# A change to a kernel

A Trainium2 kernel in raw Bass. Each change is traced through the code before it is run; then its result is given, and at the end why.

## The inputs

From the reference program:

~~~python
kernel_name = 'mk_decoder_preln_d1_seqx_r8_d90bc3'
~~~

The reference program's inputs, by name, type and shape:

~~~text
x: float32 [64, 64, 128]
ctx_1024: float32 [64, 64, 128]
L0_attn_W_DQ: float32 [128, 32]
L0_attn_b_DQ: float32 [32]
L0_attn_W_UQ: float32 [32, 1024]
L0_attn_b_UQ: float32 [1024]
L0_attn_W_DKV: float32 [128, 32]
L0_attn_b_DKV: float32 [32]
L0_attn_W_UK: float32 [32, 1024]
L0_attn_b_UK: float32 [1024]
L0_attn_W_UV: float32 [32, 1024]
L0_attn_b_UV: float32 [1024]
L0_attn_W_QR: float32 [32, 256]
L0_attn_b_QR: float32 [256]
L0_attn_W_KR: float32 [128, 32]
L0_attn_b_KR: float32 [32]
L0_attn_W_O: float32 [1024, 128]
L0_attn_b_O: float32 [128]
L0_xattn_Wg: float32 [128, 8]
L0_xattn_bg: float32 [8]
L0_xattn_W1: float32 [8, 128, 512]
L0_xattn_b1: float32 [8, 512]
L0_xattn_W2: float32 [8, 512, 128]
L0_xattn_b2: float32 [8, 128]
L0_ffn_gate_w: float32 [32, 128]
L0_ffn_gate_bias: float32 [32]
L0_ffn_w_gate: float32 [32, 64, 128]
L0_ffn_w_up: float32 [32, 64, 128]
L0_ffn_w_down: float32 [32, 128, 64]
L0_ffn_sh_gate: float32 [128, 128]
L0_ffn_sh_up: float32 [128, 128]
L0_ffn_sh_down: float32 [128, 128]
~~~

## The kernel

This version passes the check below. Parts that the changes do not touch are left out, as marked.

~~~python
import math
from contextlib import ExitStack
import concourse.bass as bass
from concourse import mybir
F32 = mybir.dt.float32
F32R = mybir.dt.float32r
U32 = mybir.dt.uint32
I32 = mybir.dt.int32
ALU = mybir.AluOpType
ACT = mybir.ActivationFunctionType
AX = mybir.AxisListType
ds = bass.ds
P = 128
T, D = 4096, 128
NT = T // P
ST = 512
NS = T // ST
TPS = ST // P
S = 64
SPT = P // S
H, DK, DC, DR = 8, 128, 32, 32
QR = DC + 1
KV = DC + DR
# ... lines 24 to 26 left out
FB = F1 // P
NC1 = E1 * FB
NBK = (2 * T + E1 * (ST - 1)) // ST
# ... lines 30 to 32 left out
NC2 = NP2 + 1
GR, GE, TOPG = 8, 4, 4
NG = NC2 // 4 * 3 + 1
NP = 6
# ... lines 37 to 55 left out
LAG1, NB1, WB, XB, BB = 4, 6, 3, 3, 6
LAG2, RB2, CB2, TB2 = 3, 4, 11, 6
BEHIND, EARLY = 8, 5
SC = 4
BG = 2
# ... lines 61 to 88 left out
def decoder_kernel(nc, x, ctx_in, W_DQ, b_DQ, W_UQ, b_UQ, W_DKV, b_DKV, W_UK, b_UK, W_UV, b_UV, W_QR, b_QR,
# ... lines 90 to 97 left out
    x_v, out_v, ctx_v = tiles(x), tiles(out), tiles(ctx_in)
    xs = nc.dram_tensor("x_sorted", (NBK * ST, D), F32, kind="Internal").ap()
    ys = nc.dram_tensor("y_sorted", (NBK * ST, D), F32, kind="Internal").ap()
    cs = nc.dram_tensor("c_rows", (NS, E2, ST), F32, kind="Internal").ap()
    xs_v, ys_v = (z.rearrange("(b p t) d -> b p t d", p=P, t=TPS) for z in (xs, ys))
    with ExitStack() as stack:
# ... lines 104 to 106 left out
        bank = [stack.enter_context(nc.psum_tensor(f"bank{i}", [P, 512], F32)) for i in range(4)]
        score_banks = stack.enter_context(nc.psum_tensor("score_banks", [P, 2, 512], F32))
        bank += [score_banks[:, i, :] for i in range(2)]
        pair_banks = stack.enter_context(nc.psum_tensor("pair_banks", [P, 2, 512], F32))
        bank += [pair_banks[:, i, :] for i in range(2)]
        x_all = sb("x_all", [P, NT, D])
        bT = sb("bT", [P, E1, FB + 1])
# ... lines 114 to 116 left out
        before = sb("before", [P, GR, GR])
# ... lines 118 to 126 left out
        ebi = sb("ebi", [P, NBK], I32)
        wraw = sb("wraw", [P, WB, 2, F1])
        bcur = sb("bcur", [P, BB, FB + 1])
        with ExitStack() as outer:
# ... lines 131 to 149 left out
            blk = sb("blk", [P, NBK])
            cmp8 = sb("cmp8", [P, E1, E1])
            fold = sb("fold", [P, NT, 4])
            cmpb = sb("cmpb", [P, NBK, E1])
            nblk, nexc, ninc, nbase = (sb(n, [P, E1]) for n in ("nblk", "nexc", "ninc", "nbase"))
            ebf = sb("ebf", [P, NBK])
# ... lines 156 to 158 left out
            ctxb = a("ctxb", [P, NS, TPS, P])
            cxT = a("cxT", [P, 2, 2, ST])
# ... lines 161 to 179 left out
            xnh, xnl = (a(n, [P, ST], F32R) for n in ("xnh", "xnl"))
            cq = a("cq", [KR, 2, ST])
            kvS = a("kvS", [2 * KV, 2, ST], F32R)
            ckvD = a("ckvD", [DC, 2, TPS * SPT, 2, S])
            kst = a("kst", [KR, 2, HP, ST])
# ... lines 185 to 192 left out
        bcb = allocator(late)("bcb", [P, NP2, ST])
        with ExitStack() as st:
# ... lines 195 to 197 left out
            xh, xl = (a(n, [P, 2, ST], F32R) for n in ("xh", "xl"))
            h1h, h1l = (a(n, [P, NB1, ST], F32R) for n in ("h1h", "h1l"))
            yT = a("yT", [P, 2, ST])
            ysb = a("ysb", [P, 2, TPS, D])
        with ExitStack() as st:
            a = allocator(st)
            Gh, Gl = (a(n, [P, NC2, P], F32R) for n in ("Gh", "Gl"))
            Uh, Ul = (a(n, [P, NC2, P], F32R) for n in ("Uh", "Ul"))
            Dn = a("Dn", [P, NC2, P])
            yg = a("yg", [P, 2, TPS, 2, D])
            fxh, fxl = (a(n, [P, 2 * ST], F32R) for n in ("fxh", "fxl"))
# ... lines 209 to 211 left out
            r_s = a("r_s", [P, RB2, ST])
            rc_s = a("rc_s", [P, CB2, ST])
            t_s = a("t_s", [P, TB2, ST])
            accS = a("accS", [P, ST])
# ... lines 216 to 218 left out
            xTt = a("xTt", [P, ST])
            scores = a("scores", [P, TPS, E2])
            sb_s, msk, rep = (a(n, [P, TPS, E2]) for n in ("sb_s", "msk", "rep"))
            pairs = a("pairs", [P, TPS * GR, 6])
            gsc = a("gsc", [P, TPS, GR])
            gtop = a("gtop", [P, TPS, 8])
            grep = a("grep", [P, TPS, GR])
# ... lines 226 to 231 stand in the diff
            return bank[4 if j == 0 else 7]
        def sem(name):
            return stack.enter_context(nc.semaphore(name))
        s_small, s_heads, s_split = (sem(n) for n in ("small_in", "heads_in", "split_in"))
# ... lines 236 to 244 left out
        s_y = [sem(f"sorted_out{i}") for i in range(2)]
# ... lines 246 to 264 left out
        B = {n: sem("f1_" + n) for n in (
            "xT_ps xh xl up r hl dn yT yt_ps ysb w1h w1l w2h w2l").split()}
        F = {n: sem("f2_" + n) for n in (
            "up gate act rc t dn accS tp x2 cmb1 cmb bst pstat prstd pnb pxn pxT_ps fxh xT fxl lg lgS back sc cw c_ps cT "
# ... lines 269 to 271 left out
        s_out = sem("out_done")
        N_SMALL, N_BIAS = 16 * 7, 16 * 6
        N_CONSTS = 9
        def f2_dst(g):
            if g < NG - 1:
                hi, lo = ((Gh, Gl), (Uh, Ul), (Dn, None))[g // 4]
                c = g % 4 * 4
                return [(hi[:, c:c + 4, :], lo[:, c:c + 4, :] if lo is not None else None, slice(0, 4))]
            return [(hi[:, NP2:NC2, :], lo[:, NP2:NC2, :] if lo is not None else None, slice(n, n + 1))
                    for n, (hi, lo) in enumerate(((Gh, Gl), (Uh, Ul), (Dn, None)))]
# ... lines 282 to 289 left out
        def _(sp):
            def load_x(part):
                t = (slice(0, 8), slice(8, 16), slice(16, NT))[part]
                sp.dma_start(x_all[:, t, :], x_v[:, t, :]).then_inc(s_xin[part], 16)
            def load_ctx(i):
                sp.dma_start(ctxb[:, i, :, :], ctx_v[:, i * TPS:(i + 1) * TPS, :]).then_inc(s_ctx[i // 2], 16)
            for dst, w in ((wq_a, W_UQ), (wk_a, W_UK), (wv_a, W_UV)):
                sp.dma_start(dst[0:DC, :, :], w.rearrange("c (h k) -> c h k", h=H)).then_inc(s_heads, 16)
            load_x(0)
            sp.dma_start(wqr_a[0:DC, :, :], W_QR.rearrange("c (h r) -> c h r", h=H)).then_inc(s_rope, 16)
            sp.dma_start(wqr_a[DC:QR, :, :], b_QR.rearrange("(o h r) -> o h r", o=1, h=H)).then_inc(s_rope, 16)
# ... lines 301 to 303 left out
            for dst, src in ((wg_a[:, 0:E1], Wg), (brow[:, :], row(bg)), (gbrow[:, :], row(gate_bias)),
                             (b1f[:, :], b1.rearrange("e (b p) -> (e b) p", p=P)), (gwf[:, :], gate_w),
                             (b2r[:, :], b2), (bo_row[:, :], row(b_O))):
                sp.dma_start(dst, src).then_inc(s_small, 16)
            load_x(2)
            sp.dma_start(wo_a[:, :, :], W_O.rearrange("(h k) d -> k h d", h=H)).then_inc(s_wo, 16)
            for i in range(4, NS):
                load_ctx(i)
            sp.wait_ge(s_ctx[NQ - 1], 32)
            sp.wait_ge(s_zsrc, 1)
            sp.dma_start(xs_v.rearrange("b p t d -> p b (t d)"),
                         wraw[:, WB - 1, 0, :].unsqueeze(1).to_broadcast([P, NBK, F1])).then_inc(s_zero, 16)
            sp.wait_ge(s_eb, 1)
            def load_raw(g):
                if g == NG - 1:
                    for n, sh in enumerate((sh_gate, sh_up, sh_down)):
                        sp.dma_start(f2_raw(g)[:, n, :], sh).then_inc(s_late, 16)
                    return
                w, e = (w_gate, w_up, w_down)[g // 4], slice(g % 4 * 8, g % 4 * 8 + 8)
# ... lines 323 to 326 left out
                sp.dma_start(dst, src).then_inc(s_late, 16)
            def load_expert(b):
                if b == WB - 1:
                    sp.wait_ge(s_zero, 16)
                if b >= WB:
                    sp.wait_ge(B["w1l"], b - WB + 1)
                    sp.wait_ge(B["w2l"], b - WB + 1)
                if b >= BB:
                    sp.wait_ge(B["yT"], b - BB + 1)
                e = sp.value_load(ebi[0:1, b:b + 1], min_val=0, max_val=E1 - 1)
                sp.dma_start(wraw[:, b % WB, 0, :].unsqueeze(1),
                             W1[ds(e, 1), :, :].rearrange("e d f -> d e f")).then_inc(s_w[b % WB], 16)
                sp.dma_start(wraw[:, b % WB, 1, :].rearrange("p (c d) -> p c d", c=FB).unsqueeze(1),
                             W2[ds(e, 1), :, :].rearrange("e (c p) d -> p e c d", p=P)).then_inc(s_w[b % WB], 16)
                sp.dma_start(bcur[:, b % BB, :].unsqueeze(1), bT[:, ds(e, 1), :]).then_inc(s_w[b % WB], 16)
            def load_sorted(b):
                if b >= XB:
# ... lines 344 to 351 stand in the diff
                sp.wait_ge(s_sc[i], NT // SC * 32)
            for b in range(XB):
                load_sorted(b)
            for b in range(NBK):
                if b + XB < NBK:
                    load_sorted(b + XB)
                if b + WB < NBK:
                    load_expert(b + WB)
                if b >= 2:
                    store_sorted(b - 2)
                if 4 <= b < 4 + NG:
                    load_raw(b - 4)
# ... lines 364 to 371 stand in the diff
                    sp.dma_start(cs[j][:, t * P:(t + 1) * P], cT[t * E2:(t + 1) * E2, :]).then_inc(s_cs, 16)
                sp.wait_ge(s_cs, 16 * TPS * (j + 1))
                rows = cs[j].rearrange("(k q) t -> q k t", q=2)
                for g in range(NBG):
                    at = slice(g * BG, (g + 1) * BG)
                    if j >= 1:
                        sp.wait_ge(F["t"], (j - 1) * NC2 + g * BG + 12)
                    before_it = j * NBG // 4 + g // 4
                    if before_it >= 1:
                        sp.wait_ge(s_bc[g % 4], 32 * before_it)
                    for q in range(2):
                        sp.dma_start(bcb[q * I2:(q + 1) * I2, at, :],
                                     rows[q:q + 1, at, :].to_broadcast([I2, BG, ST])).then_inc(s_bc[g % 4], 16)
            spread_c(0)
            for j in range(1, NS):
                if j >= 2:
                    store_out(j - 2)
# ... lines 389 to 395 stand in the diff
            def split(high, low, src):
                ch.done(pool.tensor_scalar(high, src, 1.0, 0.0, ALU.mult, ALU.add))
                return pool.tensor_tensor(low, src, high.bitcast(F32), ALU.subtract)
            ch.done(pool.memset(ident[:, :], 0.0))
            pool.affine_select(out=ident[:, :], in_=ident[:, :], compare_op=ALU.not_equal, fill=1.0, base=0,
# ... lines 401 to 412 left out
            def rstd1(part):
                pool.wait_ge(s_stat, part + 1)
                t = slice(*PARTS[part])
# ... lines 416 to 432 left out
            pool.iota(thr[:, :], pattern=[[ST, E1]], base=0, channel_multiplier=0,
                      allow_small_or_imprecise_dtypes=True).then_inc(s_consts, 1)
            pool.iota(blk[:, :], pattern=[[1, NBK]], base=0, channel_multiplier=0,
# ... lines 436 to 440 left out
            def normalise_p(n):
                pool.wait_ge(A["rden"], n + 1)
                at = sm[:, n % NP, :].rearrange("p (h t) -> p h t", h=H)
                pool.tensor_tensor(at, at, rden[:, n % NP, :, :].to_broadcast([P, H, S]), ALU.mult)\
                    .then_inc(A["p"], 1)
            def rstd_pair(m):
                pool.wait_ge(A["eps"], m // 2 + 1)
                at = mva[:, (m - 1) % 8:(m - 1) % 8 + 2, 1]
                pool.tensor_tensor(at, at, mhalf[:, 0:2], ALU.pow).then_inc(A["rstd"], 1)
# ... lines 450 to 457 left out
            def router1_positions():
                pool.wait_ge(s_cnt, 1)
                pool.wait_ge(s_base, 1)
                ch.done(pool.tensor_tensor(pa[:, :, :], pa[:, :, :], nbase[:, :].unsqueeze(2).to_broadcast([P, E1, NT]),
                                           ALU.add))
                for c, chosen in enumerate((pick, pick2)):
                    ch.done(pool.tensor_tensor(chosen[:, :, :], pa[:, :, :].rearrange("p e t -> p t e"),
                                               chosen[:, :, :], ALU.mult))
                    ch.done(pool.tensor_tensor(fold[:, :, :], chosen[:, :, 0:4], chosen[:, :, 4:8], ALU.add))
                    ch.done(pool.tensor_tensor(fold[:, :, 0:2], fold[:, :, 0:2], fold[:, :, 2:4], ALU.add))
                    ch.done(pool.tensor_tensor(posf[:, :, c:c + 1], fold[:, :, 0:1], fold[:, :, 1:2], ALU.add))
                pool.tensor_copy(posi[:, :, :], posf[:, :, :]).then_inc(s_pos, 1)
            def add_out_bias(m):
                pool.wait_ge(A["xn"], m + 1)
                xr = x_all[:, m * TPS:(m + 1) * TPS, :]
                pool.tensor_tensor(xr, xr, obb[:, :].unsqueeze(1).to_broadcast([P, TPS, D]), ALU.add).then_inc(A["xo"], 1)
# ... lines 474 to 490 left out
            def w_high(b, part):
                if part == 0:
                    pool.wait_ge(s_w[b % WB], 48 * (b // WB + 1))
                if part == 0 and b >= 2:
                    pool.wait_ge(B["up"], FB * (b - 1))
                if part == 1 and b >= 2:
                    pool.wait_ge(B["dn"], FB * (b - 1))
                pool.tensor_scalar((W1h, W2h)[part][:, b % 2, :], wraw[:, b % WB, part, :], 1.0, 0.0, ALU.mult,
                                   ALU.add).then_inc(B[("w1h", "w2h")[part]], 1)
# ... lines 500 to 509 left out
                w1_low(b)
                w_high(b, 1)
                w2_low(b)
            for b in range(2, NBK):
                w_high(b, 0)
# ... lines 515 to 521 stand in the diff
                    pool.wait_ge(F["cmb"], TPS + 2 * (j - 2))
                for c in range(2):
                    pool.indirect_dma_start(
                        out=yg[:, j % 2, t, c, :], out_offset=None, in_=ys,
                        in_offset=bass.IndirectOffsetOnAxis(ap=posi[:, j * TPS + t, c:c + 1], axis=0))\
                        .then_inc(s_yg0[t] if j == 0 else s_yg[j % 2][t // 2], 16)
            def rstd(j):
                pool.wait_ge(F["pstat"], j + 1)
                pool.tensor_tensor(mvp[:, :, 1], mvp[:, :, 1], meps[:, :], ALU.add).then_inc(F["prstd"], 1)
                pool.wait_ge(F["prstd"], 2 * j + 1)
                pool.tensor_tensor(mvp[:, :, 1], mvp[:, :, 1], mhalf[:, 0:TPS], ALU.pow).then_inc(F["prstd"], 1)
            def combine(j, h):
                pool.wait_ge(s_yg[j % 2][h], 64 * ((j + 1) // 2))
                t = slice(j * TPS + 2 * h, j * TPS + 2 * h + 2)
                for c in range(2):
                    for u in (2 * h, 2 * h + 1):
                        ch.done(pool.tensor_scalar(yg[:, j % 2, u, c, :], yg[:, j % 2, u, c, :],
                                                   wts[:, j * TPS + u, c:c + 1], 0.0, ALU.mult, ALU.add))
                    ins = pool.tensor_tensor(x_all[:, t, :], x_all[:, t, :], yg[:, j % 2, 2 * h:2 * h + 2, c, :], ALU.add)
# ... lines 541 to 552 left out
            for i in range(NS):
                for p in range(NC2):
# ... lines 555 to 557 left out
                    if i + 2 < NS and p % 2 == 0 and p < 8:
                        gather(i + 2, p // 2)
                    if i + 2 < NS and p in (8, 9):
                        combine(i + 2, p - 8)
        @block.scalar
        def _(act):
            def copy(dst, src):
                return act.activation(dst, src, ACT.Copy)
# ... lines 566 to 573 left out
            copy(warm[:, :], ident[:, 0:1])
# ... lines 575 to 577 left out
            copy(hq[:, :, 0:QR], heads[0]).then_inc(s_hqk, 1)
            act.wait_ge(s_hps, 3)
            act.wait_ge(s_consts, 2)
            copy(hv[:, :, :], heads[2][:, :, 0:DC])
            copy(hvb[:, :, 0:1], heads[2][:, :, DC:QR]).then_inc(s_hv, 1)
            def absorbed():
                act.wait_ge(s_gps, 1)
                copy(GA[:, :, :, :].rearrange("p k j c -> p j k c"),
                     bank[3][:, :].rearrange("p (j k c) -> p j k c", j=2, k=HP)).then_inc(s_G, 1)
                copy(kb[:, :], bank[4][:, 0:HP]).then_inc(s_G, 1)
            def spread_rows():
                act.wait_ge(s_rows, 1)
                copy(bgb[:, :], bank[0][:, 48:48 + E1]).then_inc(s_rowsS, 1)
                copy(gbias[:, :], bank[0][:, 64:64 + E2])
                copy(bT[:, :, 0:FB], bank[0][:, 0:NC1].rearrange("p (e c) -> p e c", c=FB))
                copy(bT[:, :, FB:FB + 1], bank[0][:, 192:192 + E1].unsqueeze(2))
                copy(gwT[:, :], bank[0][:, 128:128 + E2]).then_inc(s_rowsS, 1)
            def logits_out(q):
                act.wait_ge(s_lg1, q + 1)
                copy(lgT[:, q, :], bank[0][:, 0:2 * P]).then_inc(s_lgT, 1)
            def out_absorbed():
                act.wait_ge(s_ops, 1)
                copy(Nov[:, :, :], bank[5][:, 0:2 * D].rearrange("p (k d) -> p k d", k=2))
                copy(obz[:, :], bank[5][:, 2 * D:3 * D]).then_inc(s_N, 1)
            def out_bias():
                act.wait_ge(s_ops, 2)
                copy(obb[:, :], bank[0][:, 3 * D:4 * D]).then_inc(s_N, 1)
            def normalise1(m, t):
                if m >= 2 and t == 0:
                    act.wait_ge(A["xT"], m - 1)
                at = m * TPS + t
                for part, (first, _) in enumerate(PARTS):
                    if at == first:
                        act.wait_ge(s_rstd1, part + 1)
                ins = act.activation(xn[:, m % 2, t, :], x_all[:, at, :], ACT.Identity, bias=nm1[:, at:at + 1],
                                     scale=mv1[:, at, 1:2])
                if t == TPS - 1:
                    ins.then_inc(A["xn"], 1)
            def head(name, m, part):
# ... lines 617 to 619 left out
                if name == "xh":
# ... lines 621 to 623 left out
                    copy(xnh[:, :], bank[1][:, :]).then_inc(A["xh"], 1)
# ... lines 625 to 643 left out
                if name == "vh":
# ... lines 645 to 650 left out
                    for j in range(2):
                        at = slice(j * S, (j + 1) * S)
                        ins = copy(vf[at, q, :, j, :], vp[at, :, :])
                    ins.then_inc(A["vh"], 1)
            def exponent(n):
                act.wait_ge(A["sm"], n + 1)
                at = sm[:, n % NP, :]
                act.activation(at, at, ACT.Exp, scale=SM_SCALE).then_inc(A["exp"], 1)
            def transposed_p(n):
# ... lines 660 to 662 left out
                copy(ph[:, :], bank[6][:, :]).then_inc(A["ph"], 1)
            def values(n):
# ... lines 665 to 667 left out
                copy(uS[:, :, :], bank[7][:, 0:2 * P].rearrange("p (k t) -> p k t", t=P)).then_inc(A["uh"], 1)
# ... lines 669 to 688 left out
                    act.wait_ge(s_shift, 1)
                    act.activation(second[:, :, :], second[:, :, :], ACT.Exp).then_inc(s_exp1, 1)
            def sorted_high(b):
                act.wait_ge(B["xT_ps"], b + 1)
                if b >= 2:
# ... lines 694 to 703 stand in the diff
                if c == 2 and b + 1 < NBK:
                    sorted_high(b + 1)
                if c == 2 and 0 <= b - 2 < NBK:
                    y_tokens(b - 2)
                if n >= NCB:
# ... lines 709 to 712 left out
                if n >= NB1:
                    act.wait_ge(B["dn"], n - NB1 + 1)
                bias = bcur[:, b % BB, c:c + 1]
                act.activation(h1h[:, n % NB1, :], gate_bank1(n)[:, :], ACT.Relu, bias=bias)
                act.activation(gate_bank1(n)[:, :], gate_bank1(n)[:, :], ACT.Relu, bias=bias).then_inc(B["r"], 1)
            def normalise(j):
# ... lines 719 to 721 left out
                for t in range(2 if j == 0 else 0, TPS):
                    ins = act.activation(xnp[:, t, :], x_all[:, j * TPS + t, :], ACT.Identity, bias=nb[:, t, :],
                                         scale=mvp[:, t, 1:2])
                ins.then_inc(F["pxn"], 1)
            def prep_x(j):
                act.wait_ge(F["pxT_ps"], j + 1)
                copy(fxh[:, (j % 2) * ST:(j % 2 + 1) * ST], bank[7][:, :]).then_inc(F["fxh"], 1)
                if j >= 1:
                    copy(xTt[:, :], bank[7][:, :]).then_inc(F["xT"], 1)
            def prep_lg(j):
                act.wait_ge(F["lg"], j + 1)
                copy(lgS[:, :], logit_bank(j)[:, 0:P]).then_inc(F["lgS"], 1)
# ... lines 734 to 736 left out
                               ACT.Sigmoid).then_inc(F["sc"], 1)
            def prep_c(j):
                act.wait_ge(F["c_ps"], j + 1)
                if j >= 1:
# ... lines 741 to 750 stand in the diff
                    ins = copy(hi, f2_bank(g)[:, part, :])
                ins.then_inc(s_f2h, 1)
            act.activation(warm[:, :], one[:, :], ACT.Sigmoid)
            normalise(0)
# ... lines 755 to 765 left out
            for i in range(NS):
                for p in range(NC2):
                    n = i * NC2 + p
                    if i >= 1 and p == SLOTS["accS"]:
# ... lines 770 to 783 left out
            acc_out(NS - 1)
        @block.vector
        def _(dve):
            tt, ts = dve.tensor_tensor, dve.tensor_scalar
# ... lines 788 to 793 left out
            def statistics(first, last):
                for t in range(first, last):
                    ins = dve.bn_stats(st6[:, t, :], x_all[:, t, :])
# ... lines 797 to 800 left out
            def variance_eps(part):
                t = slice(*PARTS[part])
                ts(mv1[:, t, 1], mv1[:, t, 1], EPS, None, ALU.add).then_inc(s_stat, 1)
            def negated_mean1(part):
                dve.wait_ge(s_pow, part + 1)
                t = slice(*PARTS[part])
# ... lines 807 to 822 left out
            def keys_low():
                dve.wait_ge(s_G, 1)
                tt(GB[0:KV, :, :, :].rearrange("p k j c -> p j k c"),
                   bank[3][0:KV, :].rearrange("p (j k c) -> p j k c", j=2, k=HP),
                   GA[0:KV, :, :, :].rearrange("p k j c -> p j k c").bitcast(F32), ALU.subtract).then_inc(s_gb, 1)
            def out_bias():
                dve.wait_ge(s_small, N_SMALL)
                dve.wait_ge(s_N, 1)
                tt(obz[0:1, :], obz[0:1, :], bo_row[:, :], ALU.add).then_inc(s_orow, 1)
# ... lines 832 to 846 left out
            def reach_top(dst, values, top):
                ch.done(dve.tensor_reduce(top[:, :, :], values, AX.X, ALU.max))
                ch.done(tt(dst[:, :, :], values, top[:, :, :].to_broadcast([P, NT, E1]), ALU.is_equal))
            def first_key(dst, k):
                ch.done(tt(dst[:, :, :], dst[:, :, :], rev_b, ALU.mult))
                ch.done(dve.tensor_reduce(k[:, :, :], dst[:, :, :], AX.X, ALU.max))
            def only_first(dst, k):
                ch.done(tt(dst[:, :, :], dst[:, :, :], k[:, :, :].to_broadcast([P, NT, E1]), ALU.is_equal))
            counts = bank[0][:, NT * E1:2 * NT * E1]
            within = bank[0][:, 0:NT * E1]
            def router1_pick():
                dve.wait_ge(s_rowsS, 1)
                dve.wait_ge(s_consts, N_CONSTS)
                for half in range(2):
                    dve.wait_ge(s_back, half + 1)
                    t = slice(half * NT // 2, (half + 1) * NT // 2)
                    tt(lgt[:, t, :], pair_banks[:, half, :].rearrange("p (t c) -> p t c", c=DC)[:, :, 0:E1],
                       bgb[:, :].unsqueeze(1).to_broadcast([P, NT // 2, E1]), ALU.add).then_inc(s_lgt, 1)
# ... lines 865 to 871 left out
            def router1_picked():
                first_key(pick2, key)
                only_first(pick2, key)
                tt(lgt[:, :, :], pick[:, :, :], pick2[:, :, :], ALU.add).then_inc(s_picked, 1)
                tt(second[:, :, :], second[:, :, :], best[:, :, :], ALU.subtract).then_inc(s_shift, 1)
            def router1_counts():
# ... lines 878 to 880 left out
                tt(pa[:, :, :].rearrange("p e t -> p (e t)"), within, cum[:, 0:E1 * NT], ALU.add).then_inc(s_cnt, 1)
# ... lines 882 to 892 left out
            def router1_blocks():
                ch.done(tt(ninc[:, :], nexc[:, :], nblk[:, :], ALU.add))
                ch.done(tt(cmpb[:, :, :], ninc[:, :].unsqueeze(1).to_broadcast([P, NBK, E1]),
                           blk[:, :].unsqueeze(2).to_broadcast([P, NBK, E1]), ALU.is_le))
                ch.done(dve.tensor_reduce(ebf[:, :], cmpb[:, :, :], AX.X, ALU.add))
                ch.done(ts(ebf[:, :], ebf[:, :], float(E1 - 1), None, ALU.min))
                dve.tensor_copy(ebi[:, :], ebf[:, :]).then_inc(s_eb, 1)
            def router1_weights():
                dve.wait_ge(s_exp1, 1)
                ch.done(ts(key[:, :, :], second[:, :, :], 1.0, None, ALU.add))
                ch.done(dve.reciprocal(wts[:, :, 0:1], key[:, :, :]))
                ch.done(tt(wts[:, :, 1:2], wts[:, :, 0:1], second[:, :, :], ALU.mult))
# ... lines 905 to 919 left out
            def add_out_bias(m):
                dve.wait_ge(A["xn"], m + 1)
                xr = x_all[:, m * TPS:(m + 1) * TPS, :]
                tt(xr, xr, obb[:, :].unsqueeze(1).to_broadcast([P, TPS, D]), ALU.add).then_inc(A["xo"], 1)
            def head(name, m, part):
                q = m % 2
                if name == "xl":
                    dve.wait_ge(A["xh"], m + 1)
                    tt(xnl[:, :], bank[1][:, :], xnh[:, :].bitcast(F32), ALU.subtract).then_inc(A["xl"], 1)
                if name == "kvlo":
                    dve.wait_ge(A["kvs"], m + 1)
                    at = kvS[KV:2 * KV, q, :]
                    dve.scalar_tensor_tensor(at, bank[2][KV:2 * KV, :], bkv[KV:2 * KV, :], at.bitcast(F32),
                                             ALU.add, ALU.subtract).then_inc(A["kv"], 1)
            def residual1(n):
                dve.wait_ge(A["xo"], n // TPS + 1)
                dve.wait_ge(A["o_ps"], n + 1)
                xr = x_all[:, n, :]
                tt(xr, xr, bank[0][:, 0:D], ALU.add).then_inc(A["x1"], 1)
            def scaled(m):
# ... lines 940 to 942 left out
                ts(xsb[:, m % SC, :], x_all[:, m, :], mva[:, m % 8, 0:1], mva[:, m % 8, 1:2],
                   ALU.subtract, ALU.mult).then_inc(A["xs"], 1)
            def summed(n):
                b = n % NP
                dve.wait_ge(A["exp"], n + 1)
                dve.tensor_reduce(ssum[:, b, :, :], sm[:, b, :].rearrange("p (h t) -> p h t", h=H), AX.X, ALU.add)\
                    .then_inc(A["sum"], 1)
            def maximum(n):
# ... lines 951 to 958 left out
                tt(sm[:, b, :].rearrange("p (j k t) -> p j k t", j=2, k=HP), banked, top.to_broadcast([P, 2, HP, S]),
                   ALU.subtract).then_inc(A["sm"], 1)
            for n in range(-LEAD, NT + TAIL):
# ... lines 962 to 971 left out
                if 0 <= o < NT:
                    dve.wait_ge(A["x1"], o + 1)
                    dve.bn_stats(st6a[:, o % 2, :], x_all[:, o, :]).then_inc(A["bst"], 1)
                if 0 <= u < NT:
                    dve.wait_ge(A["sum"], u + 1)
                    dve.reciprocal(rden[:, u % NP, :, :], ssum[:, u % NP, :, :]).then_inc(A["rden"], 1)
                    if u >= NV:
                        dve.wait_ge(A["rden"], u + 1)
                        at = sm[:, u % NP, :].rearrange("p (h t) -> p h t", h=H)
                        tt(at, at, rden[:, u % NP, :, :].to_broadcast([P, H, S]), ALU.mult).then_inc(A["pv"], 1)
                if 0 <= o < NT:
                    dve.wait_ge(A["bst"], o + 1)
                    dve.bn_aggr(mva[:, o % 8, :], st6a[:, o % 2, :]).then_inc(A["mva"], 1)
                    if o % 2 == 1:
                        dve.wait_ge(A["mva"], o + 1)
                        at = mva[:, (o - 1) % 8:(o - 1) % 8 + 2, 1]
                        ts(at, at, EPS, None, ALU.add).then_inc(A["eps"], 1)
# ... lines 989 to 995 left out
                if n in CTX["copy"]:
                    context(CTX["copy"].index(n))
                statistics_rest(n)
                router1(n)
                if n % TPS == 0 and PB <= (n - 4) // TPS < NS:
# ... lines 1001 to 1003 left out
            def sorted_low(b):
                dve.wait_ge(B["xh"], b + 1)
                tt(xl[:, b % 2, :], bank[6][:, :], xh[:, b % 2, :].bitcast(F32), ALU.subtract).then_inc(B["xl"], 1)
            def y_out(b):
# ... lines 1008 to 1014 stand in the diff
                if c == 0 and 0 <= b - 2 < NBK:
                    y_out(b - 2)
                if n >= NCB:
                    continue
                if c == 2 and b + 1 < NBK:
                    sorted_low(b + 1)
                dve.wait_ge(B["r"], n + 1)
                tt(h1l[:, n % NB1, :], gate_bank1(n)[:, :], h1h[:, n % NB1, :].bitcast(F32), ALU.subtract)\
                    .then_inc(B["hl"], 1)
            for g in range(NG):
# ... lines 1025 to 1028 left out
                else:
                    dve.wait_ge(s_f2h, g + 1 if g < 8 else 9)
                    for hi, lo, part in f2_dst(g):
                        if lo is not None:
                            ins = tt(lo, f2_bank(g)[:, part, :], hi.bitcast(F32), ALU.subtract)
                ins.then_inc(s_f2l, 1)
            pc = Chain(dve, F["chain"])
            def row_statistics(j, h):
                dve.wait_ge(F["cmb"], TPS + 2 * (j - 1) + h + 1)
                for t in (2 * h, 2 * h + 1):
                    ins = dve.bn_stats(st6p[:, t, :], x_all[:, j * TPS + t, :])
# ... lines 1040 to 1050 left out
                dve.scalar_tensor_tensor(nb[:, :, :], mvp[:, :, 0:1], -1.0, mvp[:, :, 1:2], ALU.mult, ALU.mult)\
                    .then_inc(F["pnb"], 1)
            def low_x(j):
                dve.wait_ge(F["fxh"], j + 1)
                dve.wait_ge(F["xT"], j + 1)
# ... lines 1056 to 1064 stand in the diff
                v = sb_s[:, :, :].rearrange("p t (g e) -> p (t g) e", e=GE)
                tt(pairs[:, :, 0:3], v[:, :, 0:3], v[:, :, 1:4], ALU.add)
                tt(pairs[:, :, 3:5], v[:, :, 0:2], v[:, :, 2:4], ALU.add)
                pc.done(tt(pairs[:, :, 5:6], v[:, :, 0:1], v[:, :, 3:4], ALU.add))
                pc.done(dve.tensor_reduce(gsc[:, :, :].rearrange("p t g -> p (t g)"), pairs[:, :, :], AX.X, ALU.max))
            def route_rank(j):
# ... lines 1071 to 1078 left out
                pc.done(tt(grep[:, :, :], grep[:, :, :], gsc[:, :, :], ALU.not_equal))
                pc.done(tt(msk[:, :, :].rearrange("p t (g e) -> p (t g) e", e=GE),
# ... lines 1081 to 1092 left out
            def route_weights(j):
                pc.done(tt(rep[:, :, :], rep[:, :, :], msk[:, :, :], ALU.not_equal))
                pc.done(tt(rep[:, :, :], rep[:, :, :], scores[:, :, :], ALU.mult))
                pc.done(dve.tensor_reduce(csum[:, :, :], rep[:, :, :], AX.X, ALU.add))
                pc.done(ts(csum[:, :, :], csum[:, :, :], 1e-20, None, ALU.add))
# ... lines 1098 to 1105 left out
            def gated(n):
# ... lines 1107 to 1110 left out
                tt(rc_s[:, n % CB2, :], r_s[:, n % RB2, :], bank[3 + n % 3][:, :], ALU.mult).then_inc(F["rc"], 1)
            def weighted(n):
                i, p = n // NC2, n % NC2
                if n >= TB2:
                    dve.wait_ge(F["dn"], n - TB2 + 1)
                dve.wait_ge(F["rc"], n + 1)
                if p == 0:
                    dve.tensor_copy(t_s[:, n % TB2, :], rc_s[:, n % CB2, :]).then_inc(F["t"], 1)
# ... lines 1119 to 1122 left out
                tt(t_s[:, n % TB2, :], rc_s[:, n % CB2, :], bcb[:, p - 1, :], ALU.mult).then_inc(F["t"], 1)
            def combine_first(t):
                dve.wait_ge(s_yg0[t], 32)
                for c in range(2):
                    if c == 1:
                        dve.wait_ge(F["cmb1"], t + 1)
                    xr = x_all[:, t, :]
                    dve.scalar_tensor_tensor(xr, yg[:, 0, t, c, :], wts[:, t, c:c + 1], xr, ALU.mult, ALU.add)\
                        .then_inc(F[("cmb1", "cmb")[c]], 1)
                dve.wait_ge(F["cmb"], t + 1)
                dve.bn_stats(st6p[:, t, :], x_all[:, t, :]).then_inc(F["bst"], 1)
# ... lines 1134 to 1137 left out
            def normalise_first():
                for t in range(2):
                    ins = ts(xnp[:, t, :], x_all[:, t, :], mvp[:, t, 0:1], mvp[:, t, 1:2], ALU.subtract, ALU.mult)
# ... lines 1141 to 1158 left out
            for i in range(NS):
                for p in range(NC2):
                    n = i * NC2 + p
# ... lines 1162 to 1164 left out
                    if i >= 1 and p == SLOTS["x2"]:
# ... lines 1166 to 1170 left out
            residual(NS - 1)
        @block.tensor
        def _(pe):
            mm = pe.matmul
            def transpose(dst, src):
                n = src.shape[0]
                return pe.transpose(dst, src, ident[0:n, 0:n])
# ... lines 1178 to 1218 left out
            def logits1(q):
# ... lines 1220 to 1225 left out
                for i in range(2):
                    at = i * P
# ... lines 1228 to 1237 left out
            def out_absorbed():
# ... lines 1239 to 1241 left out
                for h in range(H):
                    at = slice(h % 4 * DC, (h % 4 + 1) * DC)
                    mm(bank[5][at, h // 4 * D:(h // 4 + 1) * D], hv[:, h, :], wo_a[:, h, :], start=True, stop=True)
                for h in range(H):
                    at = slice(h % 4 * DC, (h % 4 + 1) * DC)
                    ins = mm(bank[5][at, 2 * D:3 * D], hvb[:, h, :], wo_a[:, h, :], start=(h < 4), stop=(h >= 4))
                ins.then_inc(s_ops, 1)
            def out_bias():
# ... lines 1250 to 1252 left out
                mm(bank[0][:, 3 * D:4 * D], onesM[:, :], obz[:, :], start=True, stop=True).then_inc(s_ops, 1)
            def ranks():
# ... lines 1255 to 1258 left out
                mm(bank[0][:, NT * E1:2 * NT * E1], onesM[:, :], chosen, start=True, stop=True).then_inc(s_rank, 1)
# ... lines 1260 to 1265 left out
            def head(name, m, part):
# ... lines 1267 to 1300 left out
                if name == "v":
                    pe.wait_ge(A["kvh"], m + 1)
                    pe.wait_ge(A["xl"], min(m + 2, NS))
# ... lines 1304 to 1307 left out
            def output(n):
# ... lines 1309 to 1313 left out
                for c in range(2):
                    ins = mm(bank[0][:, 0:D], uS[:, c, :], Nov[:, c, :], start=(c == 0), stop=(c == 1))
# ... lines 1316 to 1328 left out
            def values(n):
# ... lines 1330 to 1338 left out
                for b in range(SPT):
                    for c in range(2):
                        p_c = ph[:, :].rearrange("p (k c b s) -> p k c b s", c=2, b=SPT, s=S)[:, :, c, b, :]
                        ins = mm(blocks(bank[7][c * S:(c + 1) * S, 0:2 * P], b),
# ... lines 1343 to 1345 left out
            def score(n):
# ... lines 1347 to 1355 left out
                for b in range(SPT):
                    at = slice(t * P + b * S, t * P + (b + 1) * S)
                    for j in range(2):
                        rows = slice(j * S, j * S + QR)
                        ins = mm(score_banks[b * S:(b + 1) * S, j, 0:HP * S].rearrange("p (k t) -> p k t", k=HP),
                                 cq[rows, m % 2, at], kst[rows, m % 2, :, at], start=True, stop=True)
# ... lines 1362 to 1393 left out
            for m in range(NT - 6, NT):
                pe.wait_ge(s_sc[m % SC], 32 * (m // SC + 1))
                for c in range(9):
                    mm(bank[0][:, c % 3 * D:(c % 3 + 1) * D], tri[:, :], onesM[:, :], start=True, stop=True)
# ... lines 1398 to 1404 left out
            def expert_up(n):
                b, c = n // FB, n % FB
# ... lines 1407 to 1411 left out
                at = slice(c * P, (c + 1) * P)
                three(gate_bank1(n)[:, :], W1h[:, b % 2, at], W1l[:, b % 2, at], xh[:, b % 2, :], xl[:, b % 2, :])\
                    .then_inc(B["up"], 1)
            def expert_down(n):
                b, c = n // FB, n % FB
                if c == 0:
                    pe.wait_ge(B["w2l"], b + 1)
                    if b >= 2:
                        pe.wait_ge(B["yT"], b - 1)
                pe.wait_ge(B["hl"], n + 1)
                at = slice(c * P, (c + 1) * P)
                ins = three(bank[2 + b % 2][:, :], W2h[:, b % 2, at], W2l[:, b % 2, at], h1h[:, n % NB1, :],
# ... lines 1424 to 1435 stand in the diff
                if n == FB:
                    unread(bank[2], 2)
                b, c = n // FB, n % FB
                if c == 2 and b + 1 < NBK:
                    to_features(b + 1)
# ... lines 1441 to 1444 left out
                if c == 1 and 0 <= b - 2 < NBK:
# ... lines 1446 to 1453 left out
            def weights_of(p):
                return NP2 if p == 0 else p - 1
            def up_product(i, p):
                n, w = i * NC2 + p, weights_of(p)
                at = slice((i % 2) * ST, (i % 2 + 1) * ST)
                xh_, xl_ = fxh[:, at], fxl[:, at]
# ... lines 1460 to 1467 left out
                    pe.wait_ge(F["sc"], 1)
                three(bank[3 + n % 3][:, :], Uh[:, w, :], Ul[:, w, :], xh_, xl_).then_inc(F["up"], 1)
            def down_product(n):
                j, p = n // NC2, n % NC2
                pe.wait_ge(F["t"], n + 1)
                if p == 0 and j >= 1:
                    pe.wait_ge(F["accS"], j)
# ... lines 1475 to 1486 stand in the diff
                    pe.wait_ge(F["cT"], j)
                if j == 0:
                    pe.wait_ge(F["pxv"], 1)
                    for t in range(TPS):
# ... lines 1491 to 1494 left out
            def prep_logits(j):
# ... lines 1496 to 1498 left out
                for t in range(TPS):
                    ins = mm(logit_bank(j)[t * E2:(t + 1) * E2, 0:P], gwT[:, :], xTt[:, t * P:(t + 1) * P],
# ... lines 1501 to 1505 left out
            def prep_c(j):
                pe.wait_ge(F["cw"], j + 1)
                if j >= 2:
                    pe.wait_ge(F["x2"], j - 1)
# ... lines 1510 to 1524 left out
            for i in range(NS):
                for p in range(NC2):
                    n = i * NC2 + p
                    if i >= 1 and p == SLOTS["tp"]:
# ... lines 1529 to 1543 left out
            for n in range(NS * NC2 - LAG2, NS * NC2):
                for m in steps[n]:
                    down_product(m)
            to_tokens(NS - 1)
# ... lines 1548 to 1566 left out
~~~

## The check

Each version is built for the chip and then run in the instruction-level simulator with its race detector on. The run must end, and the outputs must be finite and agree with the reference within bounds. A version can fail by a data race, a semaphore race, a deadlock, NaN or inf, wrong values, a read of memory that it has not written, or a refusal by the build. The simulator fills memory that was never written with NaN and refuses most reads of bytes that still belong to an earlier tile. The race detector takes semaphore waits and drains, with what follows from them, as order. Queue order serves between TensorE's matmuls and transposes, except in the row-tile case below; on another engine it does not order a compute instruction's write after an earlier compute instruction's read, whatever the distance. It also counts as data races, when nothing orders them, two engines on one PSUM bank and 32-partition quadrant, reads included; two matmuls from different row tiles of one tiling mode into one bank and quadrant; and two Pool instructions in which different Q7 cores both read or both write the same 16 partitions, the cores being counted from each operand's start partition. A wait on an engine's compute instruction covers its earlier compute instructions. Most reads of SBUF or PSUM bytes last written under another tensor's name are refused, padding included.

## Change 1, to the kernel above

~~~diff
--- before.py
+++ after.py
@@ -226,6 +226,10 @@
             nb = a("nb", [P, TPS, 1])
             top8 = a("top8", [P, TPS, 8])
             csum = a("csum", [P, TPS, 1])
+        def parts(i, n):
+            return (slice(0, ST),) if i < n - 1 else (slice(0, ST // 2), slice(ST // 2, ST))
+        def tiles_of(at):
+            return range(at.start // P, at.stop // P)
         def gate_bank1(n):
             return bank[(0, 1, 4, 5)[n % 4]]
         def logit_bank(j):
@@ -344,8 +348,11 @@
                     sp.wait_ge(B["xT_ps"], b - XB + 1)
                 sp.dma_start(xg[:, b % XB, :, :], xs_v[b]).then_inc(s_xg[b % XB], 16)
             def store_sorted(b):
-                sp.wait_ge(B["ysb"], b + 1)
-                sp.dma_start(ys_v[b], ysb[:, b % 2, :, :]).then_inc(s_y[b % 2], 16)
+                for h, at in enumerate(parts(b, NBK)):
+                    sp.wait_ge(B["ysb"], b + 1 + h)
+                    t = tiles_of(at)
+                    sp.dma_start(ys_v[b][:, t.start:t.stop, :], ysb[:, b % 2, t.start:t.stop, :])\
+                        .then_inc(s_y[b % 2], 16)
             for b in range(WB):
                 load_expert(b)
             for i in range(SC):
@@ -364,8 +371,11 @@
             for b in range(NBK - 2, NBK):
                 store_sorted(b)
             def store_out(i):
-                sp.wait_ge(F["x2"], i + 1)
-                sp.dma_start(out_v[:, i * TPS:(i + 1) * TPS, :], x_all[:, i * TPS:(i + 1) * TPS, :]).then_inc(s_out, 16)
+                for h, at in enumerate(parts(i, NS)):
+                    sp.wait_ge(F["x2"], i + 1 + h)
+                    t = tiles_of(at)
+                    t = slice(i * TPS + t.start, i * TPS + t.stop)
+                    sp.dma_start(out_v[:, t, :], x_all[:, t, :]).then_inc(s_out, 16)
             def spread_c(j):
                 sp.wait_ge(F["cT"], j + 1)
                 for t in range(TPS):
@@ -389,7 +399,7 @@
                 spread_c(j)
             store_out(NS - 2)
             store_out(NS - 1)
-            sp.wait_ge(s_out, 16 * NS)
+            sp.wait_ge(s_out, 16 * (NS + 1))
         @block.gpsimd
         def _(pool):
             ch = Chain(pool, s_pchain)
@@ -515,7 +525,7 @@
                 w1_low(b)
                 w_high(b, 1)
                 w2_low(b)
-            pool.wait_ge(s_y[0], 16 * ((NBK + 1) // 2))
+            pool.wait_ge(s_y[0], 16 * ((NBK + 1) // 2 + 1))
             pool.wait_ge(s_y[1], 16 * (NBK // 2))
             def gather(j, t):
                 if j >= 2 and t == 0:
@@ -694,10 +704,11 @@
                     act.wait_ge(B["up"], FB * (b - 1))
                 copy(xh[:, b % 2, :], bank[6][:, :]).then_inc(B["xh"], 1)
             def y_tokens(b):
-                act.wait_ge(B["yt_ps"], b + 1)
                 if b >= 2:
                     act.wait_ge(s_y[b % 2], 16 * (b // 2))
-                copy(ysb[:, b % 2, :, :].rearrange("p t d -> p (t d)"), bank[7][:, :]).then_inc(B["ysb"], 1)
+                for h, at in enumerate(parts(b, NBK)):
+                    act.wait_ge(B["yt_ps"], b + 1 + h)
+                    copy(ysb[:, b % 2, :, :].rearrange("p t d -> p (t d)")[:, at], bank[7 - h][:, at]).then_inc(B["ysb"], 1)
             sorted_high(0)
             for n in range(NCB + LAG1 + 3):
                 b, c = n // FB, n % FB
@@ -741,10 +752,11 @@
                     act.wait_ge(s_cs, 16 * TPS * j)
                 copy(cT[:, :], bank[7][:, 0:P]).then_inc(F["cT"], 1)
             def acc_out(j):
-                act.wait_ge(F["dn"], (j + 1) * NC2)
                 if j >= 1:
                     act.wait_ge(F["tp"], j)
-                copy(accS[:, :], bank[6][:, :]).then_inc(F["accS"], 1)
+                act.wait_ge(F["dn"], (j + 1) * NC2)
+                for at in parts(j, NS):
+                    copy(accS[:, at], bank[6][:, at]).then_inc(F["accS"], 1)
             for g in (*range(8), NG - 1):
                 act.wait_ge(s_f2ps, g + 1)
                 for hi, lo, part in f2_dst(g):
@@ -1008,7 +1020,9 @@
                 dve.wait_ge(B["dn"], FB * (b + 1))
                 if b >= 2:
                     dve.wait_ge(B["yt_ps"], b - 1)
-                ts(yT[:, b % 2, :], bank[2 + b % 2][:, :], bcur[:, b % BB, FB:FB + 1], None, ALU.add).then_inc(B["yT"], 1)
+                for at in parts(b, NBK):
+                    ts(yT[:, b % 2, at], bank[2 + b % 2][:, at], bcur[:, b % BB, FB:FB + 1], None, ALU.add)\
+                        .then_inc(B["yT"], 1)
             sorted_low(0)
             for n in range(NCB + LAG1 + 1):
                 b, c = n // FB, n % FB
@@ -1056,9 +1070,10 @@
                 at = slice((j % 2) * ST, (j % 2 + 1) * ST)
                 tt(fxl[:, at], bank[7][:, :], fxh[:, at].bitcast(F32), ALU.subtract).then_inc(F["fxl"], 1)
             def residual(j):
-                dve.wait_ge(F["tp"], j + 1)
-                xr = x_all[:, j * TPS:(j + 1) * TPS, :]
-                tt(xr, xr, bank[7][:, :].rearrange("p (t d) -> p t d", t=TPS), ALU.add).then_inc(F["x2"], 1)
+                xr = x_all[:, j * TPS:(j + 1) * TPS, :].rearrange("p t d -> p (t d)")
+                for h, at in enumerate(parts(j, NS)):
+                    dve.wait_ge(F["tp"], j + 1 + h)
+                    tt(xr[:, at], xr[:, at], bank[(7, 1)[h]][:, at], ALU.add).then_inc(F["x2"], 1)
             def route_groups(j):
                 dve.wait_ge(F["sc"], j + 1)
                 pc.done(tt(sb_s[:, :, :], scores[:, :, :], gbias[:, :].unsqueeze(1).to_broadcast([P, TPS, E2]), ALU.add))
@@ -1424,12 +1439,13 @@
                             h1l[:, n % NB1, :], start=(c == 0), stop=(c == FB - 1))
                 ins.then_inc(B["dn"], 1)
             def to_tokens1(b):
-                pe.wait_ge(B["yT"], b + 1)
                 if b >= 1:
                     pe.wait_ge(B["ysb"], b)
-                for t in range(TPS):
-                    ins = transpose(bank[7][:, t * P:(t + 1) * P], yT[:, b % 2, t * P:(t + 1) * P])
-                ins.then_inc(B["yt_ps"], 1)
+                for h, at in enumerate(parts(b, NBK)):
+                    pe.wait_ge(B["yT"], b + 1 + h)
+                    for t in tiles_of(at):
+                        ins = transpose(bank[7 - h][:, t * P:(t + 1) * P], yT[:, b % 2, t * P:(t + 1) * P])
+                    ins.then_inc(B["yt_ps"], 1)
             to_features(0)
             unread(bank[2], 5)
             for n in range(NCB + LAG1 + 3):
@@ -1475,12 +1491,13 @@
                 mm(bank[6][:, :], Dn[:, weights_of(p), :], t_s[:, n % TB2, :], start=(p == 0), stop=(p == NC2 - 1))\
                     .then_inc(F["dn"], 1)
             def to_tokens(j):
-                pe.wait_ge(F["accS"], j + 1)
                 if j + 2 < NS:
                     pe.wait_ge(F["sc"], j + 3)
-                for t in range(TPS):
-                    ins = transpose(bank[7][:, t * P:(t + 1) * P], accS[:, t * P:(t + 1) * P])
-                ins.then_inc(F["tp"], 1)
+                for h, at in enumerate(parts(j, NS)):
+                    pe.wait_ge(F["accS"], j + 1 + h)
+                    for t in tiles_of(at):
+                        ins = transpose(bank[(7, 1)[h]][:, t * P:(t + 1) * P], accS[:, t * P:(t + 1) * P])
+                    ins.then_inc(F["tp"], 1)
             def prep_x(j):
                 pe.wait_ge(F["pxn"], j + 1)
                 if j >= 1:
~~~

### Trace

1. The diff, in order.
 - New helpers: `parts(i, n)` gives one full slice, or two 256-column halves when i = n-1. `tiles_of` gives the 128-column tile numbers.
 - `store_sorted`: the last block is stored in two DMAs, with waits on `B["ysb"]` and increments on `s_y`.
 - `store_out`: two DMAs for the last i, with waits on `F["x2"]` and increments on `s_out`.
 - Final SP wait: 16*(NS+1).
 - Pool wait on `s_y[0]`: one more 16.
 - `y_tokens`: waits reordered, and the second half reads bank 6.
 - `acc_out`: waits reordered, two copies at the end from bank 6 to `accS`.
 - `y_out`: two halves, with two `yT` increments.
 - `residual`: halves from banks 7 and 1, with flattened `xr`.
 - `to_tokens1`: halves into banks 7 and 6.
 - `to_tokens`: halves into banks 7 and 1.

2. Constants. T = 4096 and ST = 512 give NS = 8 and TPS = 4. `fold` uses `chosen[:, :, 0:4]` and `4:8`, so E1 = 8. NBK = (8192 + 8*511)//512 = 12280//512 = 23. The zero fill gives F1 = TPS*D = 512, so FB = 4. `parts(22, 23)` gives (0:256),(256:512), and `tiles_of` gives 0,1 and 2,3. Block 0 and block 11 give one full slice with h = 0, so bank `7 - 0` = 7 and every wait keeps its old value.

3. Can the last block hang in the sorted phase? Its DVE part runs at n with c == 0, b-2 = 22: n = 96 = NCB+4, inside `range(NCB + LAG1 + 1)`, that is up to 96. It raises `yT` to 23 and 24. PE runs at n = 97, inside a range ending at 98, and waits 23 then 24; it raises `yt_ps` to 23 and 24. ACT runs at n = 98, waits those values, and raises `ysb` to 23 and 24. SP waits 23 and 24. All values are reached and none points backwards.

4. `s_y` counts. Block 22 is even, so both last DMAs raise `s_y[0]`: 12 even blocks plus one make 13*16 = 208. The pool wait is 16*((24)//2 + 1) = 208. `s_y[1]` gets 11*16 = 176, and the wait is 16*(23//2) = 176. Could two DMAs in flight on one semaphore satisfy a wait early? `y_tokens(22)` waits 176 on `s_y[0]`, which is the eleven earlier DMAs; the two last ones are issued only after `ysb` 23, which follows that wait. The only printed later wait is the full total. No semaphore race there. Whether an omitted line waits on 192 cannot be seen.

5. `ysb` bytes. ACT writes the second half of slot 0 while the first DMA reads tiles 0 and 1. The second copy covers elements 256:512, tiles 2 and 3. These are disjoint. DRAM rows of `ys_v[22]` are split along t likewise, and the gathers start after 208 and 176.

6. `yT` bytes. DVE writes columns 256:512 while PE reads 0:256: disjoint. The slot's earlier reader, block 20, is covered by `dve.wait_ge(B["yt_ps"], b - 1)` = 21. DVE reads bank 2 in both halves while PE writes banks 7 and 6. The matmuls into bank 2 are covered by `B["dn"]` at 92, the last.

7. Bank 6 in `to_tokens1(22)`. Old readers are `sorted_high(22)` on ACT and `sorted_low(22)` on DVE. DVE reads after `B["xh"]` 23, so the ACT copy is over by then; `sorted_low(22)` stands before `y_out(22)` on DVE, and PE waits `yT` 24. The Trainium skill says that engine-attached increments fire on completion, and the check lets a wait cover earlier instructions. Both old reads are therefore ordered. Bank 6 had held `bank[6][:, :]` transposes, with no open accumulation group.

8. Bank 7 and the split. PE waits `ysb` 22, so block 21's copy has left bank 7. ACT then reads bank 7 columns 0:256 while PE writes bank 6 columns 256:512. Had both halves shared a bank this would collide; PSUM collisions go by bank and quadrant according to the Trainium skill's PSUM page. ACT reads bank 6 only after `yt_ps` 24.

9. What does PE write to bank 6 after that? `down_product(0)` writes it. `if ...: pe.wait_ge(F["sc"], 1)` stands in `up_product`, and `sc` comes from ACT after the expert loop. Independently, `down_product(0)` waits `F["t"]`, which rests on DVE work behind `combine_first`, which waits `s_yg0`, gathered after `s_y[0]` 208, which needs `ysb` 24. So the ACT read is ordered before this write. The `f2_bank(g)` mapping and any `unread` filler after the loop are in omitted lines; if one used bank 6 there, nothing printed would order it. This stays open and is not assumed either way.

10. Bank 7 after the split: an omitted wait on `ysb` 23 would still cover its only remaining read, the first copy. In the printed part, `prep_x(0)` waits `pxv` 1, whose combine and gather also need `ysb` 24. SBUF reuse of `ysb` sits behind 208.

11. `acc_out`. For j = 7: `tp` ≥ 7, then `dn` ≥ 8*NC2. `accS` rises to 8 and 9. The swap of two waits on one queue cannot hang: `tp` 7 comes from `to_tokens(6)`, issued on PE before the last `down_product`. `down_product` waits `accS` ≥ j, at most 7. PE waits 8 and 9 in `to_tokens(7)`.

12. `accS` bytes: ACT copies 256:512 from bank 6 while PE reads 0:256 and writes bank 7. Different banks, disjoint columns. The next half goes to bank 1.

13. Bank 1 in `to_tokens(7)`. Up products use `bank[3 + n % 3]`, and the gate side's lines are omitted; `logit_bank` is 4 or 7. Is a gate read of bank 1 still open? The last `dn` rests on the last `t`, that on `rc`, that on the activation result `r_s`. ACT's `accS` increments follow `dn` 8*NC2, so every gate read has ended when PE writes bank 1. Its earlier matmuls are on the same queue.

14. Bank 7 in `to_tokens(7)`: the previous DVE reader `residual(6)` runs at slot x2 of i = 7, before later `t` increments that PE has waited on. `tp` rises to 8 and 9.

15. `residual(7)`: waits 8 and 9, reads bank 7 columns 0:256 while PE writes bank 1, then bank 1 columns 256:512, which PE wrote as tiles 2 and 3. `xr` flattens [P,4,128] contiguous to [P,512]; one PSUM input, legal for VectorE. `x2` becomes 8 and 9. `store_out(7)` waits 8 and 9 and stores t = 28:30 and 30:32. The second add touches other bytes than the first DMA. `s_out` reaches 9*16 = 144, equal to 16*(NS+1). `prep_c` waits at most `x2` 6.

16. Build: no new tensor or semaphore. `bank[1]` is a handle and bank 6 and 7 are views; `[:, at]` works on either. DMA slices such as `ys_v[b][:, 0:2, :]` match [P,2,128] on both sides.

17. Forecast: every printed count meets its total, and each half has its own bank. The riskiest new access is the use of bank 6 in `to_tokens1(22)`, closed on the old side by `pe.wait_ge(B["yT"], b + 1 + h)` and on the later printed side by `F["t"]`. What remains is an omitted weight transpose or filler in bank 6. The version is expected to pass; a bank race there is the next most likely result.

Verdict before the run: it passes the check (chance of passing: 77 in 100).

### Result

The version passed the check. It also gave the right result on a Trainium2 chip.

## Why change 1 passed

A near version failed with a data race:

~~~text
PsumBankConflict: PSUM bank conflict (core 0): Activation READ(pair_banks) and the earlier PE WRITE(pair_banks) both use PSUM bank 7, partitions 0-31, and nothing orders them: the earlier instruction is PE instruction #1630 and engine Activation is only synchronized with PE instructions through #1628.
Prior Instruction I-8818 :  PE Matmult out=[dt.float32@pair_banks_set+896:[[1024, 128], [1, 128]]] in=[dt.float32@ident_set:[[128, 128], [1, 128]], dt.float32@yT_set+384:[[1024, 128], [1, 128]]] start_tensor_calc=True stop_tensor_calc=True is_transpose=True tile_size=(128, 128) tile_position=(0, 0)  update:S[f1_yt_ps]++1
[cut]
~~~

From that version to this one (the hunks that bear on the fault; 2 others are left out):

~~~diff
--- before.py
+++ after.py
@@ -709,5 +709,5 @@
                 for h, at in enumerate(parts(b, NBK)):
                     act.wait_ge(B["yt_ps"], b + 1 + h)
-                    copy(ysb[:, b % 2, :, :].rearrange("p t d -> p (t d)")[:, at], bank[7][:, at]).then_inc(B["ysb"], 1)
+                    copy(ysb[:, b % 2, :, :].rearrange("p t d -> p (t d)")[:, at], bank[7 - h][:, at]).then_inc(B["ysb"], 1)
             sorted_high(0)
             for n in range(NCB + LAG1 + 3):
@@ -1074,5 +1074,5 @@
                 for h, at in enumerate(parts(j, NS)):
                     dve.wait_ge(F["tp"], j + 1 + h)
-                    tt(xr[:, at], xr[:, at], bank[7][:, at], ALU.add).then_inc(F["x2"], 1)
+                    tt(xr[:, at], xr[:, at], bank[(7, 1)[h]][:, at], ALU.add).then_inc(F["x2"], 1)
             def route_groups(j):
                 dve.wait_ge(F["sc"], j + 1)
@@ -1445,5 +1445,5 @@
                     pe.wait_ge(B["yT"], b + 1 + h)
                     for t in tiles_of(at):
-                        ins = transpose(bank[7][:, t * P:(t + 1) * P], yT[:, b % 2, t * P:(t + 1) * P])
+                        ins = transpose(bank[7 - h][:, t * P:(t + 1) * P], yT[:, b % 2, t * P:(t + 1) * P])
                     ins.then_inc(B["yt_ps"], 1)
             to_features(0)
@@ -1498,5 +1497,5 @@
                     pe.wait_ge(F["accS"], j + 1 + h)
                     for t in tiles_of(at):
-                        ins = transpose(bank[7][:, t * P:(t + 1) * P], accS[:, t * P:(t + 1) * P])
+                        ins = transpose(bank[(7, 1)[h]][:, t * P:(t + 1) * P], accS[:, t * P:(t + 1) * P])
                     ins.then_inc(F["tp"], 1)
             def prep_x(j):
~~~

The risky place is the split of the last block's hand-off between PE and Activation. After `parts(b, NBK)` yields two halves, ACT may copy the first as soon as `B["yt_ps"]` reaches 23, while PE goes on with tiles 2 and 3 behind `B["yT"]` 24. Nothing orders that copy against those transposes.

In the near version both halves used `bank[7]`. The message names the pair: an Activation read of bank 7, and the PE transpose from `yT` that updates `f1_yt_ps`. It writes at `pair_banks` offset 896 = 512 + 384, which is tile 3. Activation was synchronized only through PE #1628, and the write is #1630. The columns are disjoint, but the PSUM page of the Trainium skill puts collisions at bank and 32-partition quadrant, and the message says the same.

Here `bank[7 - h]` stands in both `to_tokens1` and `y_tokens`, so the second half goes through bank 6. The old bank 6 readers are past by then: PE waits `B["xh"]`-dependent DVE work through `yT` 24. `to_tokens` and `residual` use `bank[(7, 1)[h]]` for the same reason. There the near version's single-bank form likely had the same fault, which the message does not name. This version also ran correctly on the chip.

The trace in hindsight. The forecast was right. Step 8 decided it: it put ACT's read in bank 7 and PE's write in bank 6, and said that one shared bank would collide, which the near run shows. Recounted: NBK = 12280//512 = 23, `s_y[0]` 13*16 = 208, `s_y[1]` 176, `s_out` 9*16 = 144.

Step 9 left the `f2_bank(g)` mapping and later `unread` fillers open. Step 7 on old bank 6 contents, step 13 on the gate banks and step 14 on slot x2 also leaned on left-out lines. The pass settles them for the race detector.

To carry over. When a PSUM hand-off is split so that the reader starts on the first half while TensorE still writes the second, check that the halves lie in different banks or different 32-partition quadrants, since disjoint columns do not help. Then check that the borrowed bank's earlier readers are ordered before the new write.
